# A change to a kernel

A Trainium2 kernel in raw Bass for eight cores. Each change is traced through the code before it is run; then its result is given, and at the end why.

## The inputs

From the reference program:

~~~python
kernel_name = 'mk_xattn_ffn_d4_seqx_r8_2d1d85'
~~~

The reference program's inputs, by name, type and shape, before any split over the cores:

~~~text
x: float32 [16, 64, 512]
ctx_4096: float32 [16, 64, 512]
mask_BxSxS2_ff0: float32 [16, 64, 64]
mask_1x1xSxS2_ff0: float32 [1, 1, 64, 64]
L0_xattn_Wq_w: float32 [512, 512]
L0_xattn_Wq_b: float32 [512]
L0_xattn_Wk_w: float32 [512, 512]
L0_xattn_Wk_b: float32 [512]
L0_xattn_fn_w: float32 [512]
L0_xattn_qn_w: float32 [512]
L0_xattn_kn_w: float32 [512]
L0_ffn_base_W: float32 [512, 512]
L0_ffn_gate_W: float32 [28, 512]
L0_ffn_lora_A: float32 [28, 8, 512]
L0_ffn_lora_B: float32 [28, 512, 8]
L1_xattn_wq: float32 [512, 4096]
L1_xattn_wk: float32 [512, 1024]
L1_xattn_wv: float32 [512, 1024]
L1_xattn_wo: float32 [4096, 512]
L1_ffn_weight_packed: int32 [8192, 16]
L1_ffn_weight_scale: float16 [8192, 1]
L1_ffn_weight_var_mask: bool [8192]
L1_ffn_bias: float32 [512]
L2_xattn_Wq: float32 [4096, 512]
L2_xattn_Wk: float32 [1024, 512]
L2_xattn_Wv: float32 [1024, 512]
L2_xattn_Wo: float32 [512, 4096]
L2_xattn_q_norm_w: float32 [128]
L2_xattn_k_norm_w: float32 [128]
L2_ffn_router_w: float32 [4, 512]
L2_ffn_A: float32 [4, 16, 512]
L2_ffn_B: float32 [4, 512, 16]
L3_xattn_Wq: float32 [512, 4096]
L3_xattn_Wk: float32 [512, 512]
L3_xattn_Wv: float32 [512, 512]
L3_xattn_Wo: float32 [4096, 512]
L3_ffn_W_base: float32 [512, 512]
L3_ffn_b_base: float32 [512]
L3_ffn_A_w: float32 [16, 512]
L3_ffn_B_w: float32 [512, 16]
L3_ffn_router_w: float32 [8, 512]
L3_ffn_cores: float32 [8, 16, 16]
~~~

## The kernel

This version passes the check below. Parts that the changes do not touch are left out, as marked.

~~~python
from contextlib import ExitStack
import concourse.bass as bass
import numpy as np
from concourse import mybir
F32 = mybir.dt.float32
F32R = mybir.dt.float32r
F16 = mybir.dt.float16
I32 = mybir.dt.int32
U32 = mybir.dt.uint32
U8 = mybir.dt.uint8
ALU = mybir.AluOpType
ACT = mybir.ActivationFunctionType
AX_X = mybir.AxisListType.X
P = 128
CORES = 8
B, S, D = 16, 64, 512
BPC = B // CORES
KC = D // P
HD = 128
HEADS = 32
GH = 4
GROUPS = HEADS // GH
NEG = -1.0e30
NKV = 8 * HD
C_BLK, C_COS, C_SIN, C_IOTA, C_END = 0, 128, 256, 384, 416
LAYERS = ("L1", "L2", "L3")
LAG_Q, LAG_S, LAG_P, LAG_O = 1, 2, 3, 4
STEPS = GROUPS + LAG_O
class Ffn:
    def __init__(self, name, phase, base, bias, experts, rank, mix, scale):
        self.name, self.phase, self.base, self.bias, self.experts, self.rank = name, phase, base, bias, experts, rank
        self.mix, self.scale = mix, scale
        self.wide = experts * rank
        self.chunks = 2 if self.wide > P else 1
        self.chunk = self.wide // self.chunks if self.chunks > 1 else P
        self.down = (rank if mix else self.wide) + experts
# ... lines 37 to 39 left out
F3 = Ffn("F3", 7, True, True, 8, 16, True, 2.0)
FFNS = {f.name: f for f in (F0, F1, F2, F3)}
VALUE_STEPS = (1, 2)
def layer_blocks(lay):
    out = []
    for i in range(STEPS):
        if i < GROUPS:
            out.append((lay, "q", i))
        if lay == "L3" and i == 0:
            out += [("L3", "k", "x"), ("L3", "v", "x")]
        if lay == "L2" and i in VALUE_STEPS:
            out.append(("L2", "v", VALUE_STEPS.index(i)))
        if 0 <= i - LAG_O:
            out.append((lay, "o", i - LAG_O))
    return out
STREAM = [("L0", "k"), ("L0", "q"), ("L1", "k", 0), ("L1", "k", 1), ("L1", "v", 0), ("F0", "base"), ("L1", "v", 1)] + layer_blocks("L1")
STREAM += [("L2", "k", 0), ("F1", "base"), ("L2", "k", 1)] + layer_blocks("L2")
STREAM += [("L3", "k", "ctx"), ("L3", "v", "ctx")] + layer_blocks("L3") + [("F3", "base")]
def weight_of(block):
    return block[:2] if block[0] == "L3" and block[1] != "q" and block[1] != "o" else block
WEIGHTS = list(dict.fromkeys(weight_of(b_) for b_ in STREAM if b_[0] != "F1"))
F1_BLOCK = STREAM.index(("F1", "base"))
RING, HIGH = 10, 4
ROWS_IN = 6
PLAIN_QUERIES = 4
SPLIT_OUTPUTS = {"L1": (), "L2": (4, 5, 6), "L3": (4, 5, 6, 7)}
def native(block):
    if block[1] == "q":
        return block[0] == "L0" or block[2] < PLAIN_QUERIES
    if block[1] == "o":
        return block[2] not in SPLIT_OUTPUTS[block[0]]
    return block[1] == "base" or block[2:] == ("x",) or block[0] in ("L0", "L1") or block[:2] == ("L2", "v")
SPLITTED = [b_ for b_ in STREAM if not native(b_)]
SPLIT_AT = {("L1", i_): ("L1", "q", i_ + 2) for i_ in range(PLAIN_QUERIES - 2, GROUPS - 2)}
SPLIT_AT.update({(lay_, i_): (lay_, "q", i_ + PLAIN_QUERIES) for lay_ in ("L2", "L3") for i_ in range(GROUPS - PLAIN_QUERIES)})
SPLIT_AT.update({(lay_, g_): (lay_, "o", g_) for lay_ in ("L2", "L3") for g_ in (4, 5, 6)})
SPLIT_AT.update({("L1", 8): ("L2", "k", 0), ("L1", 9): ("L2", "k", 1), ("L2", 8): ("L3", "k", "ctx"), ("L2", 9): ("L3", "v", "ctx")})
SPLIT_AT["L3", 8] = ("L3", "o", 7)
BLOCK = KC * D
DENSE = [b_ for b_ in STREAM if b_[1] in ("k", "q", "v")]
GATES = ["F0", "F2", "F3"]
for f_, before_ in (("F0", ("L1", "v", 0)), ("F2", ("L3", "k", "ctx")), ("F3", ("L3", "q", GROUPS - 1))):
    DENSE.insert(DENSE.index(before_) + 1, (f_, "gate"))
SPLIT_PHASES = [2, 4, 6]
TURNS = [("x", 0), ("L0", "k"), ("L0", "q"), ("x", 1), ("L1", "k", 0), ("x", 2), ("L1", "k", 1)]
TURNS += [("L1", "q", g_) for g_ in range(GROUPS)]
TURNS += [("x", 3), ("L2", "k", 0), ("x", 4), ("L2", "k", 1)] + [("L2", "q", g_) for g_ in range(GROUPS)]
TURNS += [("x", 5), ("L3", "k", "ctx"), ("x", 6), ("L3", "q", 0), ("L3", "k", "x")] + [("L3", "q", g_) for g_ in range(1, GROUPS)] + [("x", 7)]
NORMED = [d_ for d_ in DENSE if d_[0] == "L2" and d_[1] in "kq"]
ROWS = [t_ for t_ in TURNS if t_[0] in ("L0", "L1", "L2", "L3")]
ROTATED = [t_ for t_ in ROWS if t_[0] == "L1"]
POOL_ADDS = [("L1", "k", 1)] + [("L1", "q", g_) for g_ in range(LAG_O, GROUPS)]
GROUP_USES = {lay_: [(lay_, g_) for g_ in range(GROUPS)] for lay_ in LAYERS}
SCORES = ["L0"] + GROUP_USES["L1"] + GROUP_USES["L2"] + GROUP_USES["L3"] + ["F3"]
PTURNS = ["L0", "F0"] + GROUP_USES["L1"] + GROUP_USES["L2"] + ["F2"] + GROUP_USES["L3"] + ["F3"]
OUTS = GROUP_USES["L1"] + GROUP_USES["L2"] + GROUP_USES["L3"]
SPLIT_OUTS = [u_ for u_ in OUTS if u_[1] in SPLIT_OUTPUTS[u_[0]]]
SUMS = ["L0", "F0", "L1", "F1", "L2", "F2", "L3", "F3"]
def build(nc, a, out):
    with ExitStack() as ctx:
        def sb(name, cols, dt=F32):
            return ctx.enter_context(nc.sbuf_tensor(name, [P, cols], dt))
        def sem(name):
            return ctx.enter_context(nc.semaphore(name))
        o_banks = ctx.enter_context(nc.psum_tensor("o_banks", [P, 2 * 512], F32))
        bank = [ctx.enter_context(nc.psum_tensor(f"bank{i}", [P, 512], F32)) for i in range(6)]
        dense_bank, turn_bank, score_bank, pt_bank, sum_bank = bank[0:2], bank[2], bank[3], bank[4], bank[5]
        o_by_batch = o_banks[:, :].rearrange("p (b f) -> p b f", b=BPC)[:, :, 0:256]
        x = sb("x", D)
        xn = sb("xn", D)
        xT, cT = [[sb(f"{n}_{p}", KC * P, F32R)[:, :].rearrange("p (c r) -> p c r", c=KC) for p in ("hi", "lo")] for n in ("xT", "cT")]
        ring, low = [], []
        for i in range(RING):
            with nc.sbuf_tensor(f"w_ring{i}", [P, BLOCK], F32) as loaded_block:
                ring.append(loaded_block)
            low.append(sb(f"w_low{i}", BLOCK, F32R))
        high = [sb(f"w_high{i}", BLOCK, F32R) for i in range(HIGH)]
        l0_rows = sb("l0_rows", 2 * D)
        c_nat, feat = l0_rows[:, 0:D], l0_rows[:, D:2 * D]
        x32 = c_nat
        gate_w = sb("gate_w", KC * F0.down)
        identity, cst = sb("identity", P), sb("cst", C_END)
        bias_rows = {"F1": sb("bias_F1", D), "F3": sb("bias_F3", D)}
        row_in = bias_rows["F1"][0:ROWS_IN, :]
        cT32 = sb("cT32", KC * P)[:, :].rearrange("p (c r) -> p c r", c=KC)
        m1, m2 = sb("m1", 4 * S), sb("m2", 4 * S)
        with nc.sbuf_tensor("up_F0", [P, 2 * D], F32) as up_f0:
            up = {"F0": up_f0}
        oT_lo = [sb(f"oT_lo{i}", GH * P, F32R)[:, :].rearrange("p (h r) -> p h r", h=GH) for i in range(2)]
        up.update({"F2": sb("up_F2", D), "F3": sb("up_F3", D)})
        cores = sb("cores", P)
        rows = [sb(f"rows{i}", D) for i in range(2)]
        rope_a, rope_b = sb("rope_a", D), sb("rope_b", D)
        squares, bk_row = rope_b, rope_a[:, :]
        kT = [sb(f"kT{i}", NKV) for i in range(2)]
        v = [sb(f"v{i}", NKV) for i in range(2)]
        qT = [sb(f"qT{i}", GH * P) for i in range(2)]
        s_sb = sb("s_sb", 512)
        probs = [sb(f"probs{i}", 512) for i in range(2)]
        pT = [sb(f"pT{i}", 512) for i in range(2)]
        xT32 = probs[0][:, :].rearrange("p (c r) -> p c r", c=KC)
        oT, oT_hi = [], []
        for i in range(2):
            with nc.sbuf_tensor(f"oT{i}", [P, GH * P], F32) as whole_output:
                oT.append(whole_output[:, :].rearrange("p (h r) -> p h r", h=GH))
            oT_hi.append(sb(f"oT_hi{i}", GH * P, F32R)[:, :].rearrange("p (h r) -> p h r", h=GH))
        hm = sb("hm", 2 * P)
        mT = sb("mT", P)
        packed, scale16, mask_words = sb("packed", 2 * D, I32), sb("scale16", 2 * D, F16), sb("mask_words", D // 2, I32)
        nib, scales = up["F0"][:, :].bitcast(I32), l0_rows[:, :]
        mask8 = mask_words[:, :].bitcast(U8)
        small = sb("small", 192)
        idx8 = sb("idx8", 8, U32)
        ident = identity[:, :]
        blk = cst[:, C_BLK:C_BLK + P]
        iota = cst[:, C_IOTA:C_IOTA + 32]
        stats, mv, rstd = small[:, 0:6], small[:, 6:8], small[:, 8:9]
        mx, sm, rc = small[:, 12:16], small[:, 16:20], small[:, 20:24]
        ss, rn = small[:, 24:28], small[:, 28:32]
        feat_ss, feat_r = small[:, 32:33], small[:, 33:34]
        ss0 = {"q": small[:, 34:35], "k": small[:, 35:36]}
        r0 = {"q": small[:, 36:37], "k": small[:, 37:38]}
        eps5, eps6, eps_q = small[:, 9:10], small[:, 10:11], small[:, 11:12]
        qk_w = small[:, 48:52]
        lg, top8, idxf = small[:, 56:88], small[:, 88:96], small[:, 96:98]
        gate_d, gate_e, gate_a, gate_r = [small[:, 98 + i:99 + i] for i in range(4)]
        norm_w, tables = small[:, 162:163], small[:, 164:188]
        fn_t, _, _, qn_t, kn_t, norms = [tables.rearrange("p (c r) -> p r c", r=ROWS_IN)[:, i, :] for i in range(ROWS_IN)]
        gates, gates2 = small[:, 104:132], small[:, 132:160]
        s_x, s_ctx, s_ident, s_cst, s_rows = sem("x_loaded"), sem("ctx_loaded"), sem("ident_loaded"), sem("cst_loaded"), sem("rows_loaded")
        s_up0, s_f1, s_up, s_gate = sem("up_F0_loaded"), sem("f1_loaded"), sem("up_loaded"), sem("gate_loaded")
        s_mask, s_bias = sem("masks_loaded"), [sem("bias_F1_loaded"), sem("bias_F3_loaded")]
        s_out = sem("out_stored")
        loaded = [sem(f"loaded{i}") for i in range(RING)]
        f1_ready = sem("f1_ready")
        w_hi, w_lo = sem("w_hi"), sem("w_lo")
        dense_full, dense_free = sem("dense_full"), [sem(f"dense_free{i}") for i in range(2)]
        rows_ready, turn_full, turn_free = sem("rows_ready"), sem("turn_full"), sem("turn_free")
        ctx_turned, ctx_plain, ctx_hi, ctx_lo, feat_turned = sem("ctx_turned"), sem("ctx_plain"), sem("ctx_hi"), sem("ctx_lo"), sem("feat_turned")
        tables_full, tables_ready = sem("tables_full"), sem("tables_ready")
        rows_spread, bk_copied, k_biased = sem("rows_spread"), sem("bk_copied"), sem("l0_k_biased")
        xn_ready, x_added, sum_full = sem("xn_ready"), sem("x_added"), sem("sum_full")
        s_full, s_free, s_shift, s_exp = sem("scores_full"), sem("scores_free"), sem("scores_shifted"), sem("scores_exp")
        p_ready, pt_full, pt_ready = sem("probs_ready"), sem("pt_full"), sem("pt_ready")
        o_full, o_copied, o_lo, wo_done = sem("o_full"), sem("o_copied"), sem("o_lo"), sem("wo_done")
        squared, act_step, eps_ready = sem("squared"), sem("act_step"), sem("eps_ready")
        var_x, root_x, var_heads, root_heads, root_l0 = sem("var_x"), sem("root_x"), sem("var_heads"), sem("root_heads"), sem("root_l0")
        x_half, x_hi, x_lo, x_plain = sem("x_half_turned"), sem("x_hi"), sem("x_half_lo"), sem("x_plain")
        rotated = sem("rotated")
        feat_ready, bias_added, mx_ready = sem("feat_ready"), sem("bias_added"), sem("mixed_ready")
        gate_in, gate_out = sem("gate_in"), sem("gate_out")
        zeroed, norm_ready = sem("zeroed"), sem("norm_ready")
        dve_step = sem("dve_step")
        def nth(uses, use):
            return uses.index(use) + 1
        def slot_loads(n):
            return len([m for m in range(n + 1) if m % RING == n % RING and m != F1_BLOCK])
        def at(*block_):
            return STREAM.index(block_)
        def summed(name):
            if name in LAYERS:
                return wo_done, nth(OUTS, (name, GROUPS - 1))
            return sum_full, nth([u for u in SUMS if u not in LAYERS], name)
        def used(n):
            block_ = STREAM[n]
            if block_[1] == "o":
                return wo_done, nth(OUTS, (block_[0], block_[2]))
            if block_[1] == "base":
                return summed(block_[0])
            return dense_full, nth(DENSE, block_)
        HALVES = [slice(0, BLOCK // 2), slice(BLOCK // 2, BLOCK)]
        def high_area(n):
            return high[SPLITTED.index(STREAM[n]) % HIGH][:, :]
        def low_area(n):
            return low[n % RING][:, :]
        def by_chunk(area):
            return area.rearrange("p (c n) -> p c n", c=KC)
        def heads(ap):
            return ap.rearrange("p (h d) -> p h d", h=GH)
        def turned(ap):
            return ap.rearrange("p (c r) -> p c r", r=P)
        x_banks = (turn_bank, pt_bank)
        def l3_rows(of):
            return [(b if of == "x" else 1 - b, slice(b * S, (b + 1) * S)) for b in range(BPC)]
        def plain_x_ready(phase, j):
            return (turn_free, nth(TURNS, ("x", phase))) if j else (x_plain, phase + 1)
        spread = {"fn": o_banks[:, D:2 * D], "bk": sum_bank[:, :]}
        def split_in(lay, i):
            return [at(*SPLIT_AT[lay, i])] if (lay, i) in SPLIT_AT else []
        def last_group(lay):
            return lay, GROUPS - 1
        def phase_of(use):
            return SUMS.index(use if use in SUMS else use[0])
        def scored(use):
            return s_full, nth(SCORES, use)
        block = ctx.enter_context(nc.Block())
        @block.sync
        def _(sp):
            sp.dma_start(x[:, :], a["x"]).then_inc(s_x, 16)
            sp.dma_start(c_nat, a["ctx"]).then_inc(s_ctx, 16)
            for n, name in enumerate(STREAM):
                if name == ("L1", "k", 0):
                    sp.dma_start(cst[:, :], a["cst"]).then_inc(s_cst, 16)
# ... lines 243 to 253 left out
                if name == ("L1", "o", 2):
                    sp.dma_start(up["F2"][:, :], a["upF2"]).then_inc(s_up, 16)
                    sp.dma_start(up["F3"][:, :], a["upF3"]).then_inc(s_up, 16)
                    sp.dma_start(cores[:, :], a["cores"]).then_inc(s_up, 16)
                if name in (("L1", "q", 7), ("L3", "q", 4)):
                    f = F2 if name[0] == "L1" else F3
                    sp.wait_ge(dense_full, nth(DENSE, ((F0 if f is F2 else F2).name, "gate")))
                    sp.dma_start(gate_w[:, 0:KC * f.down], a["g" + f.name]).then_inc(s_gate, 16)
                if name == ("L1", "o", 3):
                    sp.wait_ge(rows_spread, 3)
                    sp.dma_start(bias_rows["F1"][:, :], a["biasF1"].partition_broadcast(P)).then_inc(s_bias[0], 16)
                    sp.dma_start(bias_rows["F3"][:, :], a["biasF3"].partition_broadcast(P)).then_inc(s_bias[1], 16)
                if n == F1_BLOCK:
                    continue
                if n >= RING:
                    sp.wait_ge(*used(n - RING))
                sp.dma_start(ring[n % RING][:, :], a["w"][WEIGHTS.index(weight_of(name))]).then_inc(loaded[n % RING], 16)
            sp.wait_ge(x_added, nth(SUMS, "F3"))
            sp.dma_start(out, x[:, :]).then_inc(s_out, 16)
            sp.wait_ge(s_out, 16)
        @block.gpsimd
        def _(pool):
            pool.memset(eps5, 1e-5)
            pool.memset(eps6, 1e-6)
            pool.memset(eps_q, D * 1e-6).then_inc(eps_ready, 1)
            pool.memset(hm[:, :], 0.0).then_inc(zeroed, 1)
            for use in POOL_ADDS:
                m = ROWS.index(use)
                pool.wait_ge(rotated, nth(ROTATED, use))
                pool.wait_ge(turn_full, nth(TURNS, ROWS[m - 2]))
                nc.gpsimd.tensor_tensor(rows[m % 2][:, :], rope_a[:, :], rope_b[:, :], ALU.add).then_inc(rows_ready, 1)
            for f in (F1, F3):
                pool.wait_ge(xn_ready, f.phase + 1)
                pool.wait_ge(s_bias[f is F3], 16)
                nc.gpsimd.tensor_tensor(x[:, :], x[:, :], bias_rows[f.name][:, :], ALU.add).then_inc(bias_added, 1)
        @block.scalar
        def _(act):
            def high_half(n, j):
                m = SPLITTED.index(STREAM[n])
                if j == 0:
                    act.wait_ge(loaded[n % RING], 16 * slot_loads(n))
                if j == 0 and m >= HIGH:
                    act.wait_ge(*used(STREAM.index(SPLITTED[m - HIGH])))
                half = HALVES[j]
                nc.scalar.activation(high_area(n)[:, half], ring[n % RING][:, half], ACT.Copy).then_inc(w_hi, 1)
            def high_w(n):
                high_half(n, 0)
                high_half(n, 1)
            steps = [0]
            def chain(ins):
                steps[0] += 1
                ins.then_inc(act_step, 1)
                act.wait_ge(act_step, steps[0])
            def root(dst, src, scale, eps, done):
                chain(nc.scalar.activation(dst, src, ACT.Ln, scale=scale, bias=eps))
                nc.scalar.activation(dst, dst, ACT.Exp, scale=-0.5).then_inc(done, 1)
            def norm_x(phase):
                act.wait_ge(var_x, phase + 1)
                root(rstd, mv[:, 1:2], 1.0, eps5, root_x)
            def norm_heads(use):
                act.wait_ge(var_heads, nth(NORMED, use))
                root(rn, ss, 1.0 / HD, eps5, root_heads)
            def by_half(area, j):
                return area[:, j * 2:j * 2 + 2, :]
            def x_turned(phase, j):
                if j == 0:
                    act.wait_ge(x_half, phase + 1)
                else:
                    act.wait_ge(turn_full, nth(TURNS, ("x", phase)))
                return turned(x_banks[j][:, 0:2 * P])
            def high_x(phase):
                act.wait_ge(*plain_x_ready(phase, 1))
                nc.scalar.activation(xT[0], turned(x32), ACT.Copy).then_inc(x_hi, 1)
            def plain_x(phase):
                for j in range(2):
                    src = x_turned(phase, j)
                    dst = xT32 if phase == 0 else turned(x32)
                    nc.scalar.activation(by_half(dst, j), src, ACT.Copy).then_inc(turn_free if j else x_plain, 1)
            def copy_turned(use, dst, src, scale=1.0):
                act.wait_ge(turn_full, nth(TURNS, use))
                nc.scalar.activation(dst, src, ACT.Copy, scale=scale).then_inc(turn_free, 1)
            def turned_keys(lay, j):
                use = (lay, "k", j)
                src = heads(turn_bank[:, :])
                if lay != "L3":
                    if lay == "L2":
                        act.wait_ge(norm_ready, 1)
                    copy_turned(use, heads(kT[LAYERS.index(lay)][:, j * D:(j + 1) * D]), src, norm_w if lay == "L2" else 1.0)
                    return
                act.wait_ge(*scored(last_group("L1")))
                act.wait_ge(turn_full, nth(TURNS, use))
                dst = kT[0][:, :].rearrange("p (h b k) -> p h b k", h=4, b=BPC)
                for i, (b, place) in enumerate(l3_rows(j)):
                    ins = nc.scalar.activation(dst[:, :, b, place], src[:, :, i * S:(i + 1) * S], ACT.Copy)
                ins.then_inc(turn_free, 1)
            def values(lay, j):
                use = (lay, "v", j)
                n = DENSE.index(use)
                act.wait_ge(dense_full, n + 1)
                src = dense_bank[n % 2]
                if lay == "L3":
                    act.wait_ge(o_full, nth(OUTS, last_group("L1")))
                    for b, place in l3_rows(j):
                        ins = nc.scalar.activation(v[0][place, b * D:(b + 1) * D], src[place, :], ACT.Copy)
                else:
                    ins = nc.scalar.activation(v[LAYERS.index(lay)][:, j * D:(j + 1) * D], src[:, :], ACT.Copy)
                ins.then_inc(dense_free[n % 2], 1)
            def square_heads(use):
                n = DENSE.index(use)
                act.wait_ge(dense_full, n + 1)
                act.wait_ge(rows_ready, ROWS.index(use))
                nc.scalar.activation(squares[:, :], dense_bank[n % 2][:, :], ACT.Square).then_inc(squared, 1)
            def exp_scores(use, width, scale, total=None):
                act.wait_ge(s_shift, nth(SCORES, use))
                sv = s_sb[:, 0:width]
                if total is None:
                    nc.scalar.activation(sv, sv, ACT.Exp, scale=scale).then_inc(s_exp, 1)
                else:
                    nc.scalar.activation(sv, sv, ACT.Exp, scale=scale, accum_out=total).then_inc(s_exp, 1)
            def copy_probs(use, width=512, rows_=P, scale=1.0):
                n = PTURNS.index(use)
                act.wait_ge(pt_full, n + 1)
                if n >= 2 and PTURNS[n - 2] in OUTS:
                    act.wait_ge(o_full, nth(OUTS, PTURNS[n - 2]))
                elif n >= 2:
                    act.wait_ge(*summed(PTURNS[n - 2]))
                nc.scalar.activation(pT[n % 2][0:rows_, 0:width], pt_bank[0:rows_, 0:width], ACT.Copy, scale=scale).then_inc(pt_ready, 1)
            def copy_o(use):
                n = OUTS.index(use)
                act.wait_ge(o_full, n + 1)
                if n >= 2:
                    act.wait_ge(wo_done, n - 1)
                dst = (oT_hi if use in SPLIT_OUTS else oT)[n % 2].rearrange("p h (b r) -> p b h r", b=BPC)
                nc.scalar.activation(dst, o_by_batch.rearrange("p b (h r) -> p b h r", h=GH), ACT.Copy).then_inc(o_copied, 1)
            nc.scalar.preload_act_table_set("natural_log_exp_and_others")
            act.dma_start(row_in, a["rows"]).then_inc(s_rows, 16)
# ... lines 390 to 392 left out
            act.wait_ge(tables_full, 1)
            nc.scalar.activation(tables, score_bank[:, 0:KC * ROWS_IN], ACT.Copy).then_inc(tables_ready, 1)
            act.wait_ge(ctx_turned, 1)
            nc.scalar.activation(cT32, turned(o_banks[:, 0:D]), ACT.Copy).then_inc(ctx_plain, 1)
            plain_x(0)
            nc.scalar.activation(squares[:, :], c_nat, ACT.Square, accum_out=feat_ss).then_inc(squared, 1)
            act.wait_ge(squared, 1)
            root(feat_r, feat_ss, 1.0 / D, eps6, root_l0)
            act.wait_ge(ctx_plain, 1)
            nc.scalar.activation(cT[0], cT32, ACT.Copy).then_inc(ctx_hi, 1)
            act.wait_ge(rows_spread, 2)
            nc.scalar.activation(bk_row, spread["bk"], ACT.Copy).then_inc(bk_copied, 1)
            def l0_rows_of(j):
                return rows[ROWS.index(("L0", j)) % 2][:, :]
# ... lines 407 to 411 left out
            act.wait_ge(dense_full, nth(DENSE, ("L0", "q")))
            nc.scalar.activation(l0_rows_of("q"), dense_bank[DENSE.index(("L0", "q")) % 2][:, :], ACT.Copy).then_inc(rows_ready, 1)
            act.wait_ge(rows_ready, nth(ROWS, ("L0", "q")))
            act.sem_inc(dense_free[DENSE.index(("L0", "q")) % 2], 1)
# ... lines 416 to 425 left out
            def ffn(f, between=None):
                act.wait_ge(gate_in, ("F0", "F2", "F3").index(f.name) + 1)
                if f.mix:
                    nc.scalar.activation(gates[:, 0:f.experts], gates[:, 0:f.experts], ACT.Exp, accum_out=gate_a).then_inc(gate_out, 1)
                else:
                    nc.scalar.activation(gate_e, gate_d, ACT.Exp).then_inc(gate_out, 1)
                if between:
                    between()
                copy_probs(f.name, f.chunks * P, f.chunk, 1.0 if f.mix else f.scale)
                if f.mix:
                    act.wait_ge(s_full, nth(SCORES, f.name))
                    nc.scalar.activation(mT[:, :], score_bank[:, 0:P], ACT.Copy, scale=f.scale).then_inc(mx_ready, 1)
            def copy_queries(use):
                n = OUTS.index(use)
                if n >= 2:
                    act.wait_ge(*scored(OUTS[n - 2]))
                copy_turned((use[0], "q", use[1]), qT[n % 2][:, :].rearrange("p (b h r) -> p h b r", b=BPC, h=GH),
                            turn_bank[:, :].rearrange("p (h b r) -> p h b r", h=GH, b=BPC))
# ... lines 444 to 536 left out
            norm_x(6)
            plain_x(6)
            values("L3", "ctx")
            high_x(6)
            attend("L3")
            norm_x(7)
            plain_x(7)
            ffn(F3)
        @block.vector
        def _(dve):
            steps = [0]
            def mark(ins):
                steps[0] += 1
                ins.then_inc(dve_step, 1)
                return steps[0]
            def chain(ins):
                dve.wait_ge(dve_step, mark(ins))
            def low_w(n):
                m = SPLITTED.index(STREAM[n])
                dve.wait_ge(w_hi, 2 * m + 2)
                nc.vector.tensor_tensor(low_area(n), ring[n % RING][:, :], high_area(n).bitcast(F32), ALU.subtract).then_inc(w_lo, 1)
            def low_x(phase):
                dve.wait_ge(x_hi, SPLIT_PHASES.index(phase) + 1)
                nc.vector.tensor_tensor(xT[1], turned(x32), xT[0].bitcast(F32), ALU.subtract).then_inc(x_lo, 1)
            def layer_norm(phase, between=None):
                chain(nc.vector.bn_stats(stats, x[:, :]))
                nc.vector.bn_aggr(mv, stats).then_inc(var_x, 1)
                if between:
                    between()
                dve.wait_ge(root_x, phase + 1)
                if phase >= 1:
                    dve.wait_ge(turn_full, nth(TURNS, ("x", phase - 1)))
                nc.vector.tensor_scalar(xn[:, :], x[:, :], mv[:, 0:1], rstd, ALU.subtract, ALU.mult).then_inc(xn_ready, 1)
            def add_sum(name, biases=0):
                if biases:
                    dve.wait_ge(bias_added, biases)
                dve.wait_ge(*summed(name))
                nc.vector.tensor_tensor(x[:, :], sum_bank[:, :], x[:, :], ALU.add).then_inc(x_added, 1)
                dve.wait_ge(x_added, nth(SUMS, name))
            def rows_of(use):
                n = ROWS.index(use)
                if n >= 1:
                    dve.wait_ge(rows_ready, n)
                if n >= 2:
                    dve.wait_ge(turn_full, nth(TURNS, ROWS[n - 2]))
                return rows[n % 2][:, :]
            def rope(use):
                n = DENSE.index(use)
                if use not in POOL_ADDS:
                    dst = rows_of(use)
                dve.wait_ge(rows_ready, ROWS.index(use))
# ... lines 588 to 597 left out
                if use not in POOL_ADDS:
                    nc.vector.tensor_tensor(dst, rope_a[:, :], rope_b[:, :], ALU.add).then_inc(rows_ready, 1)
            def norm_heads(use):
                n = DENSE.index(use)
                dst = rows_of(use)
                dve.wait_ge(squared, 3 + nth(NORMED, use))
                nc.vector.tensor_reduce(ss, heads(squares[:, :]), AX_X, ALU.add).then_inc(var_heads, 1)
                dve.wait_ge(root_heads, nth(NORMED, use))
                nc.vector.tensor_tensor(heads(dst), heads(dense_bank[n % 2][:, :]), rn.unsqueeze(2).to_broadcast([P, GH, HD]), ALU.mult)\
                    .then_inc(rows_ready, 1)
                dve.wait_ge(rows_ready, nth(ROWS, use))
                dve.sem_inc(dense_free[n % 2], 1)
            def copy_rows(use):
                n = DENSE.index(use)
                dst = rows_of(use)
                dve.wait_ge(dense_full, n + 1)
                nc.vector.tensor_copy(dst, dense_bank[n % 2][:, :]).then_inc(rows_ready, 1)
                dve.wait_ge(rows_ready, nth(ROWS, use))
                dve.sem_inc(dense_free[n % 2], 1)
            def take_rows(use):
                {"L1": rope, "L2": norm_heads, "L3": copy_rows}[use[0]](use)
            def gates_top2(f, bank_):
# ... lines 620 to 626 left out
                chain(nc.vector.max(top8, logits))
                nc.vector.tensor_tensor(gate_d, top8[:, 1:2], top8[:, 0:1], ALU.subtract).then_inc(gate_in, 1)
                chain(nc.vector.max_index(idx8[:, :], top8, logits))
                chain(nc.vector.tensor_copy(idxf, idx8[:, 0:2]))
# ... lines 631 to 635 left out
                mark(nc.vector.reciprocal(gate_r, gate_a))
                dve.wait_ge(dve_step, max(first, second))
                chain(nc.vector.tensor_tensor(gates[:, 0:e], gates[:, 0:e], gates2[:, 0:e], ALU.add))
                return bank_[:, 0:w].rearrange("p (e r) -> p e r", e=e)
            def gates_all(f, bank_):
                e, r = f.experts, f.rank
                chain(nc.vector.tensor_reduce(gate_d, bank_[:, r:r + e], AX_X, ALU.max))
                nc.vector.tensor_scalar(gates[:, 0:e], bank_[:, r:r + e], gate_d, None, ALU.subtract).then_inc(gate_in, 1)
                dve.wait_ge(gate_out, 3)
                chain(nc.vector.reciprocal(gate_r, gate_a))
                return bank_[:, 0:r].unsqueeze(1).to_broadcast([P, e, r])
            def middle(f):
                n = DENSE.index((f.name, "gate"))
                dve.wait_ge(dense_full, n + 1)
                dve.wait_ge(zeroed, 1)
                h = (gates_all if f.mix else gates_top2)(f, dense_bank[n % 2])
                e = f.experts
                nc.vector.scalar_tensor_tensor(out=hm[:, 0:f.wide].rearrange("p (e r) -> p e r", e=e), in0=h, scalar=gate_r,
                                               in1=gates[:, 0:e].unsqueeze(2).to_broadcast([P, e, f.rank]),
                                               op0=ALU.mult, op1=ALU.mult).then_inc(p_ready, 1)
                dve.wait_ge(p_ready, nth(PTURNS, f.name))
                dve.sem_inc(dense_free[n % 2], 1)
            def f1_nibbles(part):
                if part:
                    chain(nc.vector.tensor_scalar(packed[:, :], packed[:, :], 15, None, ALU.bitwise_and))
                else:
                    chain(nc.vector.tensor_scalar(nib, packed[:, :], 4, 15, ALU.logical_shift_right, ALU.bitwise_and))
            def f1_scales(part):
                if part:
                    chain(nc.vector.tensor_tensor(scales, scale16[:, :], scales, ALU.mult))
                else:
                    dve.wait_ge(s_f1, 3 * 16)
                    chain(nc.vector.tensor_scalar(scales, mask8, 0.5, 0.5, ALU.mult, ALU.add))
            def f1_weight(half):
                dve.wait_ge(*used(F1_BLOCK - RING))
                dst = ring[F1_BLOCK % RING][:, HALVES[half]].rearrange("p (s n) -> p s n", s=2)
                of_half = slice(half * D, (half + 1) * D)
                for part, src in enumerate((packed[:, :], nib)):
                    nc.vector.scalar_tensor_tensor(out=dst[:, part, :], in0=src[:, of_half], scalar=-8.0, in1=scales[:, of_half],
                                                   op0=ALU.add, op1=ALU.mult).then_inc(f1_ready, 1)
            dve.wait_ge(s_x, 16)
            layer_norm(0)
            dve.wait_ge(ctx_plain, 1)
            dve.wait_ge(tables_ready, 1)
            nc.vector.tensor_tensor(oT[0], cT32, fn_t.unsqueeze(2).to_broadcast([P, KC, P]), ALU.mult).then_inc(feat_turned, 1)
            nc.vector.tensor_tensor(norm_w, norms[:, 0:1], norms[:, 1:2], ALU.mult).then_inc(norm_ready, 1)
            chain(nc.vector.tensor_tensor(qk_w, qn_t, kn_t, ALU.mult))
# ... lines 683 to 686 left out
            dve.wait_ge(ctx_hi, 1)
            nc.vector.tensor_tensor(cT[1], cT32, cT[0].bitcast(F32), ALU.subtract).then_inc(ctx_lo, 1)
            use = ("L0", "k")
            k_rows = rows_of(use)
            dve.wait_ge(bk_copied, 1)
            dve.wait_ge(dense_full, nth(DENSE, use))
            nc.vector.scalar_tensor_tensor(out=k_rows, in0=dense_bank[DENSE.index(use) % 2][:, :], scalar=feat_r, in1=bk_row,
                                           op0=ALU.mult, op1=ALU.add).then_inc(k_biased, 1)
            dve.wait_ge(k_biased, 1)
            dve.sem_inc(dense_free[DENSE.index(use) % 2], 1)
# ... lines 697 to 699 left out
            nc.vector.tensor_tensor(qT[1][:, :].rearrange("p (c r) -> p c r", c=KC), turn_bank[:, :].rearrange("p (c r) -> p c r", c=KC),
                                    qk_w.unsqueeze(2).to_broadcast([P, KC, P]), ALU.mult).then_inc(turn_free, 1)
            sv = s_sb[:, 0:P]
            dve.wait_ge(s_cst, 16)
            dve.wait_ge(s_full, 1)
            dve.wait_ge(root_l0, 3)
            nc.vector.scalar_tensor_tensor(out=sv, in0=score_bank[:, 0:P], scalar=r0["q"], in1=blk,
                                           op0=ALU.mult, op1=ALU.add).then_inc(s_free, 1)
            dve.wait_ge(s_free, 1)
            chain(nc.vector.tensor_reduce(mx[:, 0:1], sv, AX_X, ALU.max))
            nc.vector.tensor_scalar(sv, sv, mx[:, 0:1], None, ALU.subtract).then_inc(s_shift, 1)
            dve.wait_ge(s_exp, 1)
            chain(nc.vector.reciprocal(rc[:, 0:1], sm[:, 0:1]))
# ... lines 713 to 717 left out
            def attend(lay):
# ... lines 719 to 721 left out
                def shift_scores(use):
                    dve.wait_ge(p_ready, PTURNS.index(use))
                    dve.wait_ge(s_full, nth(SCORES, use))
                    src = score_bank[:, 0:4 * w].rearrange("p (j k) -> p j k", j=4)
                    if not wide:
                        m = m1 if lay == "L1" else m2
                        nc.vector.scalar_tensor_tensor(out=s_sb[:, 0:4 * w], in0=score_bank[:, 0:4 * w], scalar=float(HD) ** -0.5, in1=m[:, :],
                                                       op0=ALU.mult, op1=ALU.add).then_inc(s_free, 1)
                        dve.wait_ge(s_free, nth(SCORES, use))
                        src = sv
                    chain(nc.vector.tensor_reduce(mx, src, AX_X, ALU.max))
                    nc.vector.tensor_tensor(sv, src, mx.unsqueeze(2).to_broadcast([P, 4, w]), ALU.subtract).then_inc(s_shift, 1)
                def low_o(use):
                    n = OUTS.index(use)
                    dve.wait_ge(o_copied, n + 1)
                    hi, lo = [o[n % 2].rearrange("p h (b r) -> p b h r", b=BPC) for o in (oT_hi, oT_lo)]
                    nc.vector.tensor_tensor(lo, o_by_batch.rearrange("p b (h r) -> p b h r", h=GH), hi.bitcast(F32), ALU.subtract).then_inc(o_lo, 1)
                def probabilities(use):
                    dve.wait_ge(s_exp, nth(SCORES, use))
                    chain(nc.vector.tensor_reduce(sm, sv, AX_X, ALU.add))
                    chain(nc.vector.reciprocal(rc, sm))
                    n = OUTS.index(use)
                    if n >= 2:
                        dve.wait_ge(pt_full, nth(PTURNS, OUTS[n - 2]))
                    dst = probs[n % 2][:, 0:4 * w].rearrange("p (j k) -> p j k", j=4)
                    nc.vector.tensor_tensor(dst, sv, rc.unsqueeze(2).to_broadcast([P, 4, w]), ALU.mult).then_inc(p_ready, 1)
# ... lines 748 to 820 left out
            layer_norm(5)
            take_rows(("L3", "k", "ctx"))
            middle(F2)
            add_sum("F2")
            layer_norm(6)
            attend("L3")
            add_sum("L3")
            layer_norm(7)
            middle(F3)
            add_sum("F3", 2)
        @block.tensor
        def _(pe):
            def stream(dst, n, lhs, first, last, high=None, low=None, between={}):
                whi, wlo = by_chunk(high_area(n)), by_chunk(low_area(n))
                m = SPLITTED.index(STREAM[n])
                def high_low():
                    for c in range(KC):
                        if c == 0:
                            pe.wait_ge(w_lo, m + 1)
                        yield nc.tensor.matmul(dst, lhs(c)[0], wlo[:, c, :], start=False, stop=last and not low and c == KC - 1)
                def low_high():
                    for c in range(KC):
                        if low:
                            low(c)
                        yield nc.tensor.matmul(dst, lhs(c)[1], whi[:, c, :], start=False, stop=last and bool(low) and c == KC - 1)
                for c in range(KC):
                    if c % 2 == 0:
                        pe.wait_ge(w_hi, 2 * m + c // 2 + 1)
                    if high:
                        high(c)
                    nc.tensor.matmul(dst, lhs(c)[0], whi[:, c, :], start=first and c == 0, stop=False)
                def both():
                    yield from high_low() if low else low_high()
                    yield from low_high() if low else high_low()
                for c, ins in enumerate(both()):
                    if c in between:
                        between[c]()
                return ins
            def stream_raw(dst, n, lhs, first, last, between={}, ready=None):
                w = by_chunk(ring[n % RING][:, :])
                pe.wait_ge(*((f1_ready, 4) if n == F1_BLOCK else (loaded[n % RING], 16 * slot_loads(n))))
                for c in range(KC):
                    if ready:
                        ready(c)
                    ins = nc.tensor.matmul(dst, lhs(c), w[:, c, :], start=first and c == 0, stop=last and c == KC - 1)
                    if c in between:
                        between[c]()
                return ins
            def high_of(phase):
                return lambda c: c == 0 and pe.wait_ge(x_hi, SPLIT_PHASES.index(phase) + 1)
            def low_of(phase):
                return lambda c: c == 0 and pe.wait_ge(x_lo, SPLIT_PHASES.index(phase) + 1)
            def x_rows(c):
                return [p[:, c, :] for p in xT]
            def ctx_rows(c):
                return [p[:, c, :] for p in cT]
            def plain_of(phase):
                def wait(c):
                    if c % 2 == 0:
                        pe.wait_ge(*plain_x_ready(phase, c // 2))
                return wait
            def bank_free(use):
                n = DENSE.index(use)
                if n >= 2:
                    pe.wait_ge(dense_free[n % 2], (n - 2) // 2 + 1)
                return dense_bank[n % 2][:, :]
            def dense_ctx(use, between={}):
                stream_raw(bank_free(use), at(*use), lambda c: cT32[:, c, :], True, True, between).then_inc(dense_full, 1)
            def dense_x(use, phase, between={}):
                stream_raw(bank_free(use), at(*use), lambda c: x32[:, c * P:(c + 1) * P], True, True, between, plain_of(phase)).then_inc(dense_full, 1)
            def dense(use, lhs, phase=None, between={}):
                n = DENSE.index(use)
                w = STREAM.index(use)
                bank_free(use)
                waits = (high_of(phase), low_of(phase)) if phase is not None else (None, None)
                stream(dense_bank[n % 2][:, :], w, lhs, True, True, *waits, between).then_inc(dense_full, 1)
            def gate(f):
                n = DENSE.index((f.name, "gate"))
                pe.wait_ge(s_gate, 16 * nth(GATES, f.name))
                pe.wait_ge(dense_free[n % 2], (n - 2) // 2 + 1)
                for c in range(KC):
                    plain_of(f.phase)(c)
                    ins = nc.tensor.matmul(dense_bank[n % 2][:, 0:f.down], x32[:, c * P:(c + 1) * P], gate_w[:, c * f.down:(c + 1) * f.down],
                                           start=c == 0, stop=c == KC - 1)
                ins.then_inc(dense_full, 1)
            def turn(use, src, every_second=False):
                n = TURNS.index(use)
                if n >= 1:
# ... lines 909 to 921 left out
            def turn_ctx():
                for c in range(KC):
                    ins = nc.tensor.transpose(o_banks[:, c * P:(c + 1) * P], c_nat[:, c * P:(c + 1) * P], ident)
                ins.then_inc(ctx_turned, 1)
            def spread_row(i, dst, stop=True):
                return nc.tensor.matmul(dst, ident[0:ROWS_IN, i:i + 1].to_broadcast([ROWS_IN, P]), row_in, start=True, stop=stop)
            def turn_tables():
                for c in range(KC):
                    ins = nc.tensor.transpose(score_bank[:, c * ROWS_IN:(c + 1) * ROWS_IN], row_in[:, c * P:(c + 1) * P], ident[0:ROWS_IN, 0:ROWS_IN])
                ins.then_inc(tables_full, 1)
            def turn_x(phase):
                if phase:
                    pe.wait_ge(pt_ready, max([0] + [nth(PTURNS, u) for u in PTURNS if phase_of(u) < phase]))
                pe.wait_ge(xn_ready, phase + 1)
                turn(("x", phase), xn[:, :], phase == F1.phase)
            def turn_rows(use):
                pe.wait_ge(rows_ready, nth(ROWS, use))
                turn(use, rows[ROWS.index(use) % 2][:, :])
            def base(f, last, between={}):
                return stream_raw(sum_bank[:, :], at(f.name, "base"), lambda c: x32[:, c * P:(c + 1) * P], True, last, between, plain_of(f.phase))
            def turn_middle(f):
                n = PTURNS.index(f.name)
                pe.wait_ge(p_ready, n + 1)
                pe.wait_ge(pt_ready, n)
                for c in range(f.chunks):
                    ins = nc.tensor.transpose(pt_bank[0:f.chunk, c * P:(c + 1) * P], hm[:, c * f.chunk:(c + 1) * f.chunk], ident)
                ins.then_inc(pt_full, 1)
            def mix(f):
                n = PTURNS.index(f.name)
                pe.wait_ge(s_up, 3 * 16)
                pe.wait_ge(pt_ready, n + 1)
                nc.tensor.matmul(score_bank[:, 0:P], cores[:, :], pT[n % 2][:, 0:P], start=True, stop=True).then_inc(s_full, 1)
            def experts_up(f):
                n = PTURNS.index(f.name)
                pe.wait_ge(*((s_up0, 16) if f is F0 else (s_up, 3 * 16)))
                pe.wait_ge(pt_ready, n + 1)
                if f.mix:
                    pe.wait_ge(mx_ready, 1)
                mid = mT if f.mix else pT[n % 2]
                for c in range(f.chunks):
                    ins = nc.tensor.matmul(sum_bank[:, :], mid[0:f.chunk, c * P:(c + 1) * P], up[f.name][0:f.chunk, c * D:(c + 1) * D],
                                           start=not f.base and c == 0, stop=c == f.chunks - 1)
                ins.then_inc(sum_full, 1)
            def keep_clock(times):
                for _ in range(times):
                    nc.tensor.matmul(score_bank[:, :], cT[0][:, 0, :], cT[0].rearrange("p c r -> p (c r)"), start=True, stop=True)
# ... lines 968 to 976 left out
            pe.wait_ge(feat_turned, 1)
            stream_raw(k_bank, at("L0", "k"), lambda c: oT[0][:, c, :], True, True).then_inc(dense_full, 1)
            spread_row(2, q_bank, False).then_inc(rows_spread, 1)
            stream_raw(q_bank, at("L0", "q"), lambda c: xT32[:, c, :], False, True, ready=plain_of(0)).then_inc(dense_full, 1)
            turn_rows(("L0", "k"))
            pe.wait_ge(ctx_plain, 1)
            def scores_l0():
                pe.wait_ge(turn_free, nth(TURNS, ("L0", "q")))
                for c in range(KC):
                    ins = nc.tensor.matmul(score_bank[:, 0:P], qT[0][:, c * P:(c + 1) * P], qT[1][:, c * P:(c + 1) * P],
                                           start=c == 0, stop=c == KC - 1)
                ins.then_inc(s_full, 1)
            dense_ctx(("L1", "k", 0), {0: lambda: turn_rows(("L0", "q")), 2: scores_l0})
            def turn_l0():
                pe.wait_ge(p_ready, 1)
                nc.tensor.transpose(pt_bank[:, 0:P], s_sb[:, 0:P], ident).then_inc(pt_full, 1)
            def attended_l0():
                pe.wait_ge(pt_ready, 1)
                pe.wait_ge(feat_ready, 1)
                nc.tensor.matmul(sum_bank[:, :], pT[0][:, 0:P], feat, start=True, stop=True).then_inc(sum_full, 1)
            dense_ctx(("L1", "k", 1), {1: turn_l0, 2: attended_l0})
            dense_ctx(("L1", "v", 0), {2: lambda: turn_x(1)})
# ... lines 999 to 1046 left out
                    def turn_probs(g):
                        n = PTURNS.index((lay, g))
                        slot = OUTS.index((lay, g)) % 2
                        pe.wait_ge(p_ready, n + 1)
                        pe.wait_ge(pt_ready, n)
                        for j in range(4 if wide else 2):
                            ins_ = nc.tensor.transpose(pt_bank[:, j * P:(j + 1) * P], probs[slot][:, j * P:(j + 1) * P], ident)
                        ins_.then_inc(pt_full, 1)
# ... lines 1055 to 1085 left out
                        def next_parts():
                            output(g + 1)
                            if i < GROUPS + LAG_S - 1:
                                scores(i + 1 - LAG_S)
# ... lines 1090 to 1126 left out
def kernel(**inputs):
# ... lines 1128 to 1130 left out
    def by_input(m):
        return m.reshape(KC, P, m.shape[1]).transpose(1, 0, 2).reshape(P, KC * m.shape[1])
    def pad(m, n):
        out = np.zeros((n,) + m.shape[1:], m.dtype)
        out[:m.shape[0]] = m
        return out
# ... lines 1137 to 1159 left out
    cst[:, C_COS:C_COS + HD] = np.tile(np.concatenate([np.cos(ang), np.cos(ang)], axis=1), (BPC, 1))
    cst[:, C_SIN:C_SIN + HD] = np.tile(np.concatenate([-np.sin(ang), np.sin(ang)], axis=1), (BPC, 1))
# ... lines 1162 to 1168 left out
    shared = {
# ... lines 1170 to 1176 left out
        "m2": np.tile(m2, (2, 4)),
# ... lines 1178 to 1188 left out
    for core in range(CORES):
        own = slice(core * BPC, (core + 1) * BPC)
        m1 = np.tile(f["mask_BxSxS2_ff0"][own][::-1].transpose(1, 0, 2).reshape(S, BPC * S), (2, 2))
# ... lines 1192 to 1195 left out
    aps = {k: nc.dram_tensor(f"in_{k}", v.shape, mybir.dt.from_np(v.dtype), kind="ExternalInput").ap() for k, v in maps[0].items()}
    out = nc.dram_tensor("out_x", (P, D), F32, kind="ExternalOutput").ap()
# ... lines 1198 to 1201 left out
~~~

## The check

Each version is built for the chip and then run in the instruction-level simulator with its race detector on. The run must end, and the outputs must be finite and agree with the reference within bounds. A version can fail by a data race, a semaphore race, a deadlock, NaN or inf, wrong values, a read of memory that it has not written, or a refusal by the build. The simulator fills memory that was never written with NaN and refuses most reads of bytes that still belong to an earlier tile.

## Change 1, to the kernel above

~~~diff
--- before.py
+++ after.py
@@ -70,6 +70,8 @@
         return block[2] not in SPLIT_OUTPUTS[block[0]]
     return block[1] == "base" or block[2:] == ("x",) or block[0] in ("L0", "L1") or block[:2] == ("L2", "v")
 SPLITTED = [b_ for b_ in STREAM if not native(b_)]
+ADDED = [b_ for b_ in SPLITTED if b_[0] in ("L2", "L3") and b_[1] == "q"]
+SUBTRACTED = [b_ for b_ in SPLITTED if b_ not in ADDED]
 SPLIT_AT = {("L1", i_): ("L1", "q", i_ + 2) for i_ in range(PLAIN_QUERIES - 2, GROUPS - 2)}
 SPLIT_AT.update({(lay_, i_): (lay_, "q", i_ + PLAIN_QUERIES) for lay_ in ("L2", "L3") for i_ in range(GROUPS - PLAIN_QUERIES)})
 SPLIT_AT.update({(lay_, g_): (lay_, "o", g_) for lay_ in ("L2", "L3") for g_ in (4, 5, 6)})
@@ -129,7 +131,10 @@
         up.update({"F2": sb("up_F2", D), "F3": sb("up_F3", D)})
         cores = sb("cores", P)
         rows = [sb(f"rows{i}", D) for i in range(2)]
-        rope_a, rope_b = sb("rope_a", D), sb("rope_b", D)
+        with nc.sbuf_tensor("rope_a", [P, D], F32) as rope_a:
+            pass
+        xT_negated = sb("xT_negated", KC * P, F32R)[:, :].rearrange("p (c r) -> p c r", c=KC)
+        rope_b = sb("rope_b", D)
         squares, bk_row = rope_b, rope_a[:, :]
         kT = [sb(f"kT{i}", NKV) for i in range(2)]
         v = [sb(f"v{i}", NKV) for i in range(2)]
@@ -172,7 +177,7 @@
         s_out = sem("out_stored")
         loaded = [sem(f"loaded{i}") for i in range(RING)]
         f1_ready = sem("f1_ready")
-        w_hi, w_lo = sem("w_hi"), sem("w_lo")
+        w_hi, w_lo, w_added = sem("w_hi"), sem("w_lo"), [sem(f"w_added{i}") for i in range(HIGH)]
         dense_full, dense_free = sem("dense_full"), [sem(f"dense_free{i}") for i in range(2)]
         rows_ready, turn_full, turn_free = sem("rows_ready"), sem("turn_full"), sem("turn_free")
         ctx_turned, ctx_plain, ctx_hi, ctx_lo, feat_turned = sem("ctx_turned"), sem("ctx_plain"), sem("ctx_hi"), sem("ctx_lo"), sem("feat_turned")
@@ -212,6 +217,11 @@
             return high[SPLITTED.index(STREAM[n]) % HIGH][:, :]
         def low_area(n):
             return low[n % RING][:, :]
+        def low_ready(n):
+            if STREAM[n] in ADDED:
+                i = ADDED.index(STREAM[n])
+                return w_added[i % HIGH], 16 * (i // HIGH + 1)
+            return w_lo, SUBTRACTED.index(STREAM[n]) + 1
         def by_chunk(area):
             return area.rearrange("p (c n) -> p c n", c=KC)
         def heads(ap):
@@ -283,6 +293,10 @@
                 pool.wait_ge(turn_full, nth(TURNS, ROWS[m - 2]))
                 nc.gpsimd.tensor_tensor(rows[m % 2][:, :], rope_a[:, :], rope_b[:, :], ALU.add).then_inc(rows_ready, 1)
             for f in (F1, F3):
+                if f is F3:
+                    for i, block_ in enumerate(ADDED):
+                        pool.wait_ge(w_hi, 2 * SPLITTED.index(block_) + 2)
+                        pool.dma_start(low_area(at(*block_)), high_area(at(*block_)), accum_op=ALU.add).then_inc(w_added[i % HIGH], 16)
                 pool.wait_ge(xn_ready, f.phase + 1)
                 pool.wait_ge(s_bias[f is F3], 16)
                 nc.gpsimd.tensor_tensor(x[:, :], x[:, :], bias_rows[f.name][:, :], ALU.add).then_inc(bias_added, 1)
@@ -295,7 +309,7 @@
                 if j == 0 and m >= HIGH:
                     act.wait_ge(*used(STREAM.index(SPLITTED[m - HIGH])))
                 half = HALVES[j]
-                nc.scalar.activation(high_area(n)[:, half], ring[n % RING][:, half], ACT.Copy).then_inc(w_hi, 1)
+                nc.scalar.activation(high_area(n)[:, half], ring[n % RING][:, half], ACT.Copy, scale=-1.0 if STREAM[n] in ADDED else 1.0).then_inc(w_hi, 1)
             def high_w(n):
                 high_half(n, 0)
                 high_half(n, 1)
@@ -323,6 +337,8 @@
                 return turned(x_banks[j][:, 0:2 * P])
             def high_x(phase):
                 act.wait_ge(*plain_x_ready(phase, 1))
+                if phase != SPLIT_PHASES[0]:
+                    nc.scalar.activation(xT_negated, turned(x32), ACT.Copy, scale=-1.0)
                 nc.scalar.activation(xT[0], turned(x32), ACT.Copy).then_inc(x_hi, 1)
             def plain_x(phase):
                 for j in range(2):
@@ -552,12 +568,18 @@
             def chain(ins):
                 dve.wait_ge(dve_step, mark(ins))
             def low_w(n):
+                if STREAM[n] in ADDED:
+                    return
                 m = SPLITTED.index(STREAM[n])
                 dve.wait_ge(w_hi, 2 * m + 2)
                 nc.vector.tensor_tensor(low_area(n), ring[n % RING][:, :], high_area(n).bitcast(F32), ALU.subtract).then_inc(w_lo, 1)
             def low_x(phase):
                 dve.wait_ge(x_hi, SPLIT_PHASES.index(phase) + 1)
-                nc.vector.tensor_tensor(xT[1], turned(x32), xT[0].bitcast(F32), ALU.subtract).then_inc(x_lo, 1)
+                whole, rounded = turned(x32), xT[0].bitcast(F32)
+                if phase == SPLIT_PHASES[0]:
+                    nc.vector.tensor_tensor(xT[1], whole, rounded, ALU.subtract).then_inc(x_lo, 1)
+                else:
+                    nc.vector.tensor_tensor(xT[1], rounded, whole, ALU.subtract).then_inc(x_lo, 1)
             def layer_norm(phase, between=None):
                 chain(nc.vector.bn_stats(stats, x[:, :]))
                 nc.vector.bn_aggr(mv, stats).then_inc(var_x, 1)
@@ -836,7 +858,7 @@
                 def high_low():
                     for c in range(KC):
                         if c == 0:
-                            pe.wait_ge(w_lo, m + 1)
+                            pe.wait_ge(*low_ready(n))
                         yield nc.tensor.matmul(dst, lhs(c)[0], wlo[:, c, :], start=False, stop=last and not low and c == KC - 1)
                 def low_high():
                     for c in range(KC):
@@ -848,7 +870,8 @@
                         pe.wait_ge(w_hi, 2 * m + c // 2 + 1)
                     if high:
                         high(c)
-                    nc.tensor.matmul(dst, lhs(c)[0], whi[:, c, :], start=first and c == 0, stop=False)
+                    top = xT_negated[:, c, :] if STREAM[n] in ADDED else lhs(c)[0]
+                    nc.tensor.matmul(dst, top, whi[:, c, :], start=first and c == 0, stop=False)
                 def both():
                     yield from high_low() if low else low_high()
                     yield from low_high() if low else high_low()
~~~

### Trace

1. The hunks in diff order.
 - `ADDED` and `SUBTRACTED` partition `SPLITTED`.
 - `rope_a` closes its allocation at once, and `xT_negated` (F32R) follows it.
 - `w_added` is four semaphores. `w_lo` stays.
 - `low_ready(n)` picks the semaphore and count for PE.
 - Pool gets eight accumulating DMAs between the F1 and F3 bias adds.
 - `high_half` writes `-W` rounded for `ADDED`.
 - `high_x` writes `xT_negated` in phases 4 and 6.
 - `low_w` skips `ADDED`. `low_x` swaps its operands in phases 4 and 6.
 - `stream` waits on `low_ready` and uses `xT_negated` for the top product of `ADDED`.

2. Indices. `SPLITTED` by hand: L1 q4..q7 are 0..3, L2 k 4,5, L2 q4..q7 6..9, L2 o4..o6 10..12, L3 k,v ctx 13,14, L3 q4..q7 15..18, L3 o4..o7 19..22. `ADDED` is 6..9 and 15..18, eight blocks. `SUBTRACTED` has fifteen. With the `ADDED` calls returning early, the `w_lo` increments number the `SUBTRACTED` blocks in the same order, so L2 o4 waits for 7: four L1 queries, two L2 keys, itself. This closes.

3. Signs. Is the sum still x·W? For `ADDED`, high is -Wh, so the top product is (-xh)(-Wh). `xT[1]` in phases 4 and 6 is `rounded - whole` = -xl, and (-xl)(-Wh) = xl·Wh. The low area should become W + (-Wh) = Wl, and xh·Wl keeps its sign. Does any non-added block read the negated `xT[1]`? L3 x keys and values are native, L2 values are native, groups 0..3 are native, L1 queries use phase 2, where the order is unchanged. Context blocks multiply the context, and split outputs use `oT_hi`/`oT_lo`. Which `lhs` each call in `attend` passes is left out. On the printed lines the signs agree.

4. `xT_negated` over `rope_a`. Sizes: KC * P * 4 = 2048 bytes and D * 4 = 2048, so nothing after it moves. Could the phase 4 write hit a live `rope_a`? The last reader is the Pool add for ("L1","q",7). PE turns those rows after `rows_ready`, and ("x", 4) comes later in `TURNS`. `high_x(4)` waits for `turn_free` of ("x", 4). Phase 2 skips the write while rope still runs. Ordered.

5. Does `x_hi` cover the extra activation? The increment is on the second ACTIVATE, and the Trainium skill's PSUM page calls the ScalarE queue strict FIFO and says an engine-attached update fires on completion. The two writes go to different buffers. `high_of` makes PE wait for `x_hi` before the first top product, so `xT_negated` is written under its own name before it is read. In phase 6 the wait on ("x", 6) lies behind PE's L2 query streams, so no old reader remains.

6. `w_added`. i = 0: semaphore 0, 16. i = 3: semaphore 3, 16. i = 4: semaphore 0, 32. i = 7: semaphore 3, 32. Could DMA 4 help meet the wait for 16? Its `w_hi` wait is 2*15+2 = 32, and ACT's high half for m = 15 first waits for `used` of m = 11, L2 o5, which PE finishes after it has consumed L2 q4. So DMA 4 starts after that wait was met. Each slot has one transfer in flight.

7. Pool's place in the queue. The F1 add waits for `xn_ready` 4 (phase 3), before the L2 queries exist. Then the eight waits run 14, 16, 18, 20, 32, 34, 36, 38. The F3 add waits for phase 7, after L3. No wait needs something Pool issues later, so no cycle shows.

8. Reuse of the areas. SP reloads slot n % RING only after `used(n)`, and a dense block's `dense_full` follows PE's wait on `w_added`. The high area's reuse has the same guard. ACT's reads of the ring end before `w_hi` reaches 2m+2, which Pool waits for. No overlap.

9. Legality of the DMA. It is SBUF to SBUF, issued from Pool, 128 partitions by 2048 elements, F32R on both sides. The Trainium skill's DMA page ties both accumulation and casting to the GpSimd queue and says a float32r destination casts. It does not say that the two cannot be combined. No refusal follows from it, though this is some risk.

10. What does the accumulation read? `pool.dma_start(low_area(...), high_area(...), accum_op=ALU.add)` needs W in the destination. The same DMA page states that the accumulate reads its destination and writes it later. Who wrote those bytes? The allocation is `with nc.sbuf_tensor(f"w_ring{i}", ...)`, closed, and then `sb(f"w_low{i}", BLOCK, F32R)` on the same 8 KiB. The last writer is SP's `sp.dma_start(ring[n % RING][:, :], ...)`, under the name `w_ring`. The destination is `w_low`.

11. Can an earlier write under `w_low` close that? For L2 q4 the slot was reloaded through `ring` after any older block, and `low_w` returns before writing. Nothing writes `w_low` between the load and the accumulate. Formerly `low_w` read `ring[n % RING]` and `high_area(n)` and only wrote `low_area(n)`, so `w_low` was always written before PE read it. The new transfer is the first read through `w_low` of bytes that `w_ring` still holds. By the stated check, such a read is refused; numerically the bytes are the wanted W.

12. Weighing. Signs, counts, aliasing of `rope_a` and queue order all hold. What stays open is the accumulate's read of its destination under the later name, certain on every schedule at ADDED 0 if the simulator counts that read. Should it not count, the values are right and the version passes. The dtype combination is a smaller risk. The forecast is a refused read at the first accumulating DMA, with moderate confidence.

Verdict before the run: it reads memory that it has not written, or goes out of bounds (chance of passing: 43 in 100).

### Result

The version read memory that it had not written, or went out of bounds.

~~~text
RuntimeError: Attempt to read data for sbuf tensor w_low2 (id: 17) accessed memory that's potentially conflicting with
  - w_ring2 (line 115, 
~~~

## Trying a fix

Step 10 names this fault. Block L2 q4 has index 32 in `STREAM`, hence slot 2: `w_ring2` is the load's name and `w_low2` the accumulate's destination. The message is cut after line 115. The load needs the later name, and ACT must read by it too.

~~~diff
--- before.py
+++ after.py
@@ -216,4 +216,6 @@
         def high_area(n):
             return high[SPLITTED.index(STREAM[n]) % HIGH][:, :]
+        def loaded_area(n):
+            return low[n % RING][:, :].bitcast(F32) if STREAM[n] in ADDED else ring[n % RING][:, :]
         def low_area(n):
             return low[n % RING][:, :]
@@ -278,5 +280,5 @@
                 if n >= RING:
                     sp.wait_ge(*used(n - RING))
-                sp.dma_start(ring[n % RING][:, :], a["w"][WEIGHTS.index(weight_of(name))]).then_inc(loaded[n % RING], 16)
+                sp.dma_start(loaded_area(n), a["w"][WEIGHTS.index(weight_of(name))]).then_inc(loaded[n % RING], 16)
             sp.wait_ge(x_added, nth(SUMS, "F3"))
             sp.dma_start(out, x[:, :]).then_inc(s_out, 16)
@@ -310,5 +312,5 @@
                     act.wait_ge(*used(STREAM.index(SPLITTED[m - HIGH])))
                 half = HALVES[j]
-                nc.scalar.activation(high_area(n)[:, half], ring[n % RING][:, half], ACT.Copy, scale=-1.0 if STREAM[n] in ADDED else 1.0).then_inc(w_hi, 1)
+                nc.scalar.activation(high_area(n)[:, half], loaded_area(n)[:, half], ACT.Copy, scale=-1.0 if STREAM[n] in ADDED else 1.0).then_inc(w_hi, 1)
             def high_w(n):
                 high_half(n, 0)
~~~

The eight added blocks are loaded, rounded from, accumulated into and multiplied under `w_low`, so no read crosses names. The view as F32 keeps the load free of a cast on the SP queue. Counts, bytes and space stay the same. The new risk is that the build may refuse an F32R matmul operand whose tensor also has an F32 writer; the accumulate's own arithmetic on F32R also runs for the first time. Chance of passing: 62 in 100.

The patched version was refused by the build.

~~~text
DOES NOT COMPILE: [INTERNAL_ERROR] [NCC_INLA001] Unhandled exception with message: === BIR verification failed ===
Reason: Instruction output is consumed by FP32r matmult I-2221 but is not rounded to FP32r
Instruction: I-123
Opcode: DMACopy
Instruction Source: (DMACopy: I-123)Source Kernel "kernel:"File "kernel.py",line 282
Output index: 0
Argument AP:
Access Pattern: [[2048,128],[1,2048]]
Offset: 0
Memory Location: {w_low2}@SB<0,45184>(128x8192)#Internal DebugInfo: <w_low2||[128, 2048]>
[cut]
~~~

### A second try, on top of the first

The first try fell short. Its names are not shown at fault in a run, because the build stops earlier. `I-123` is a `DMACopy` into `w_low2`, offset 0, pattern 128 by 2048: likely the SP load at `loaded_area(n)`, written as F32. FP32r matmult `I-2221` consumes `w_low2`, and the accumulate between them does not excuse the load. So the bytes under `w_low` may not come unrounded from this load, while under `w_ring` the simulator refuses them to another name. W as this load writes it therefore cannot be the destination. The repair makes it the source and accumulates into the high area, which ACT wrote as rounded -W in F32R; the sum is the same low part. PE must first finish both products that read -W, so they come first and a new semaphore tells Pool.

~~~diff
--- before.py
+++ after.py
@@ -177,5 +177,5 @@
         s_out = sem("out_stored")
         loaded = [sem(f"loaded{i}") for i in range(RING)]
-        f1_ready = sem("f1_ready")
+        f1_ready, high_read = sem("f1_ready"), sem("high_read")
         w_hi, w_lo, w_added = sem("w_hi"), sem("w_lo"), [sem(f"w_added{i}") for i in range(HIGH)]
         dense_full, dense_free = sem("dense_full"), [sem(f"dense_free{i}") for i in range(2)]
@@ -216,8 +216,6 @@
         def high_area(n):
             return high[SPLITTED.index(STREAM[n]) % HIGH][:, :]
-        def loaded_area(n):
-            return low[n % RING][:, :].bitcast(F32) if STREAM[n] in ADDED else ring[n % RING][:, :]
         def low_area(n):
-            return low[n % RING][:, :]
+            return high_area(n) if STREAM[n] in ADDED else low[n % RING][:, :]
         def low_ready(n):
             if STREAM[n] in ADDED:
@@ -280,5 +278,5 @@
                 if n >= RING:
                     sp.wait_ge(*used(n - RING))
-                sp.dma_start(loaded_area(n), a["w"][WEIGHTS.index(weight_of(name))]).then_inc(loaded[n % RING], 16)
+                sp.dma_start(ring[n % RING][:, :], a["w"][WEIGHTS.index(weight_of(name))]).then_inc(loaded[n % RING], 16)
             sp.wait_ge(x_added, nth(SUMS, "F3"))
             sp.dma_start(out, x[:, :]).then_inc(s_out, 16)
@@ -298,6 +296,6 @@
                 if f is F3:
                     for i, block_ in enumerate(ADDED):
-                        pool.wait_ge(w_hi, 2 * SPLITTED.index(block_) + 2)
-                        pool.dma_start(low_area(at(*block_)), high_area(at(*block_)), accum_op=ALU.add).then_inc(w_added[i % HIGH], 16)
+                        pool.wait_ge(high_read, i + 1)
+                        pool.dma_start(low_area(at(*block_)), ring[at(*block_) % RING][:, :], accum_op=ALU.add).then_inc(w_added[i % HIGH], 16)
                 pool.wait_ge(xn_ready, f.phase + 1)
                 pool.wait_ge(s_bias[f is F3], 16)
@@ -312,5 +310,5 @@
                     act.wait_ge(*used(STREAM.index(SPLITTED[m - HIGH])))
                 half = HALVES[j]
-                nc.scalar.activation(high_area(n)[:, half], loaded_area(n)[:, half], ACT.Copy, scale=-1.0 if STREAM[n] in ADDED else 1.0).then_inc(w_hi, 1)
+                nc.scalar.activation(high_area(n)[:, half], ring[n % RING][:, half], ACT.Copy, scale=-1.0 if STREAM[n] in ADDED else 1.0).then_inc(w_hi, 1)
             def high_w(n):
                 high_half(n, 0)
@@ -858,14 +856,19 @@
                 whi, wlo = by_chunk(high_area(n)), by_chunk(low_area(n))
                 m = SPLITTED.index(STREAM[n])
+                added = STREAM[n] in ADDED
+                late = bool(low) and not added
                 def high_low():
                     for c in range(KC):
                         if c == 0:
                             pe.wait_ge(*low_ready(n))
-                        yield nc.tensor.matmul(dst, lhs(c)[0], wlo[:, c, :], start=False, stop=last and not low and c == KC - 1)
+                        yield nc.tensor.matmul(dst, lhs(c)[0], wlo[:, c, :], start=False, stop=last and not late and c == KC - 1)
                 def low_high():
                     for c in range(KC):
                         if low:
                             low(c)
-                        yield nc.tensor.matmul(dst, lhs(c)[1], whi[:, c, :], start=False, stop=last and bool(low) and c == KC - 1)
+                        ins = nc.tensor.matmul(dst, lhs(c)[1], whi[:, c, :], start=False, stop=last and late and c == KC - 1)
+                        if added and c == KC - 1:
+                            ins.then_inc(high_read, 1)
+                        yield ins
                 for c in range(KC):
                     if c % 2 == 0:
@@ -876,6 +879,6 @@
                     nc.tensor.matmul(dst, top, whi[:, c, :], start=first and c == 0, stop=False)
                 def both():
-                    yield from high_low() if low else low_high()
-                    yield from low_high() if low else high_low()
+                    yield from high_low() if late else low_high()
+                    yield from low_high() if late else high_low()
                 for c, ins in enumerate(both()):
                     if c in between:
~~~

Every writer of a high area now has F32R output, and the ring is read only under its own name. PE signals after its last read of -W and waits for 16 or 32 before it reads the low part, so the overwrite is ordered; the count of `w_added` is unchanged. The risks are a refusal of an F32 source accumulated into F32R, and an added block that receives `low`, whose wait for `x_lo` now comes earlier. Chance of passing: 66 in 100.

The patched version passed the check.

The run confirms the patched version in the simulator, with its signs, counts and order; it was not run on a chip. The patch cures the fault: Pool still forms the low part of the eight added blocks, and DVE stays free of it. It gives up an overlap, since the accumulate now starts after PE's eight products with `whi`, and PE waits for it. No printed line calls for another mend. No run tested any hunk alone.

## Why change 1 failed

The deciding rule comes from the check as stated: most reads, under a later name, of bytes that still belong to an earlier tensor are refused, and this accumulate's read of its destination is one. Before the change `low_w` protected these lines, because it read W through `ring` and only wrote `low_area`.

The first try met a second rule, shown by the build's message: a load from a kernel input whose output an FP32r matmult consumes must round that output to FP32r, and here a later accumulate that writes F32R over the same bytes does not excuse it. Loading W under `w_low` meets the first rule by the names in the code, though no run reached that test, and breaks this one. With W as the source and ACT's rounded -W as the destination, both hold.

On a chip the failing order looks harmless (not run): `loaded`, `w_hi` and Pool's wait order load and accumulate, and the bytes are W.

The trace in hindsight. Steps 10 and 11 decided it, and they hold. Recounted: L2 queries at 6 to 9 and L3 queries at 15 to 18 of 23 `SPLITTED` blocks, Pool waits 14 to 20 and 32 to 38, and L2 o4 waiting for 7.

Step 12 left open whether the simulator counts a DMA's destination read; the first run settles that it does. Its other branch, that the version would pass if the read did not count, stays untested. Step 9's doubt is narrowed: the failing version reached the simulator with an F32R source, and the patched version accumulates an F32 source into an F32R destination and passes.

Step 3 rested on `lhs` arguments in left-out lines of `attend`. The failing version stopped before any comparison of values, but the patched version keeps the same signs and its values agree with the reference.

To carry over. When a plain write into a buffer that shares bytes with an earlier-named tensor becomes an accumulating DMA, treat its destination as a read and find the write under that same name that precedes it. If an FP32r matmul consumes the buffer, check that this write is rounded too.
